# First phase regrouped: feature products, held tiles, scaling and g_dram stores work on a pair of row blocks and half the batch instead of one block and the whole batch

A Trainium2 kernel in Tile, reviewed for correctness before it was run.

## The reference

~~~python
import numpy as np
import jax
import jax.numpy as jnp
def _softmax(x, axis=-1):
    return jax.nn.softmax(x, axis=axis)
def _gelu(x):
    return jax.nn.gelu(x, approximate=True)
def _silu(x):
    return jax.nn.silu(x)
def _sigmoid(x):
    return jax.nn.sigmoid(x)
def _layernorm(x, axis=-1, eps=1e-5):
    m = jnp.mean(x, axis=axis, keepdims=True)
    v = jnp.var(x, axis=axis, keepdims=True)
    return (x - m) / jnp.sqrt(v + eps)
def _scatter_add(tgt, idx, src, axis=0):
    return tgt.at[idx].add(src)
def _segment_sum(src, seg, n):
    return jax.ops.segment_sum(src, seg, n)
kernel_name = 'mk_adj_resnorm_d1_adj_256_13a3ee'
def setup_inputs(seed: int = 0):
    np.random.seed(seed)
    _w = jnp.asarray
    def _rec_inputs():
        import jax
        import jax.numpy as jnp
        _gk = jax.random.key(seed)
        x = 7.22e-05 + 1 * jax.random.normal(jax.random.fold_in(_gk, 1), (8, 4096, 256), jnp.float32)
        _w = (1.0 + jnp.arange(4096, dtype=jnp.float32)) ** -0.5
        _w = _w / _w.mean()
        _pij = jnp.clip(0.00195312 * _w[:, None] * _w[None, :], 0.0, 1.0)
        _a = jax.random.uniform(jax.random.fold_in(_gk, 2), (4096, 4096)) < _pij
        _a = jnp.logical_or(_a, jnp.swapaxes(_a, -1, -2))
        _a = jnp.logical_or(_a, jnp.eye(4096, dtype=bool))
        _af = _a.astype(jnp.float32)
        _af = _af * jax.random.uniform(jax.random.fold_in(_gk, 3), (4096, 4096), jnp.float32, 0.05, 0.119748)
        adj = _af
        return x, adj
    x, adj = _rec_inputs()
    def _L0_gnn_setup():
        import jax, jax.numpy as jnp
        import numpy as np
        B, N, F_IN, F_OUT = (8, 4096, 256, 256)
        key = jax.random.key(seed)
        k1, k2, k3 = jax.random.split(key, 3)
        H = jax.random.normal(k1, (B, N, F_IN), dtype=jnp.float32)
        W = jax.random.normal(k2, (F_IN, F_OUT), dtype=jnp.float32) * (1.0 / np.sqrt(F_IN))
        A = jax.random.normal(k3, (N, N), dtype=jnp.float32) * (1.414 * np.sqrt(2.0 / (N + N)))
        return {'H': H, 'W': W, 'A': A}
    _L0_gnn_all = _L0_gnn_setup()
    _L0_gnn_in = {k: v for k, v in _L0_gnn_all.items() if k in ('W', )}
    del _L0_gnn_all
    return {
        "x": x,
        "adj": adj,
        "L0_gnn_W": _L0_gnn_in["W"],
    }
def reference(x, adj, L0_gnn_W):
    import jax
    import jax.numpy as jnp
    def _L0_gnn_ref(H, W, A):
        import jax, jax.numpy as jnp
        import numpy as np
        B, N, F_IN, F_OUT = (8, 4096, 256, 256)
        HW = jnp.einsum('bnf,fo->bno', H, W)
        A_norm = jax.nn.relu((A + A.T) * 0.5)
        D = jnp.sum(A_norm, axis=1)
        D_safe = jnp.where(D > 0, D, 1.0)
        d_inv_sqrt = jnp.where(D > 0, D_safe ** (-0.5), 0.0)
        DAD = d_inv_sqrt[:, None] * A_norm * d_inv_sqrt[None, :]
        L_norm = jnp.eye(N, dtype=H.dtype) - DAD
        out = jnp.einsum('nm,bmo->bno', L_norm, HW)
        return jax.nn.relu(out)
    x = _layernorm(x + _L0_gnn_ref(x, L0_gnn_W, adj), axis=-1)
    return x
~~~

## The kernel before

This version passed the check below.

Parts that the change does not touch are left out, as marked.

~~~python
from contextlib import ExitStack, nullcontext
import numpy as np
import concourse.bass as bass
import concourse.tile as tile
from concourse import mybir
from concourse.masks import make_identity
from concourse._compat import with_exitstack
F32 = mybir.dt.float32
AF = mybir.ActivationFunctionType
ALU = mybir.AluOpType
AX = mybir.AxisListType
BF16 = mybir.dt.bfloat16
I32 = mybir.dt.int32
U32 = mybir.dt.uint32
U8 = mybir.dt.uint8
UNITS = [
    (
        [(6, 6), (4, 14), (4, 28), (4, 20), (2, 34), (2, 12), (0, 0), (2, 4)],
        [(66, 2, 42), (204, 2, 24), (131, 2, 38), (37, 2, 40), (14, 2, 26), (13, 2, 0), (107, 2, 18), (30, 2, 32), (151, 2, 2)],
        (2, 36),
        [1, 20, 14, 15, 7, 9, 3, 10, 4, 13, 16, 8, 21, 0, 5, 11, 18, 12, 19, 2, 17, 6],
        4,
# ... lines 23 to 145 left out
SEQ = [*range(1, 10), 0, *range(10, 16)]
HUBS = [2] * 16
# ... lines 148 to 155 left out
):
    nc = tc.nc
    B, N, F = x.shape
    FO = w.shape[1]
    P = 128
    S = 512
    A = S // P
    NS = N // S
    NB = N // P
    FC = F // P
    G = B * FO
    NU = NB // 2
    Q = 64
    E = 32
    QU = P // E
    NE = 2 * QU
    HOLD = 10
    RING = 12
    TAIL = 4
    EPS = 1e-5
    FIRST = NE + 7
    NM = max(FIRST, *(len(kinds) for _, kinds, *_ in UNITS))
    NC = G // S
    M1 = NB + 1
    L = P // 2
    T = 2
    BLOCKS = [[1, NB - 2], *([T * u, T * u + 1] for u in range(1, NU - 1)), [NB - 1]]
    ALONE = 3
    def blocks(u):
        return len(BLOCKS[u])
    def woven(w):
        return 0 < w < NB // T - 1
    def rows_of(ap, m, bs=slice(None)):
        if not woven(m // T):
            return ap[bs, m * P : (m + 1) * P, :].rearrange("b p f -> p b f")
        return pair_of(ap, m // T, bs)[:, :, m % T, :]
    def pair_of(ap, w, bs):
        return ap[bs, w * T * P : (w + 1) * T * P, :].rearrange("b (p t) f -> p b t f", t=T)
    def firsts(u):
# ... lines 195 to 213 left out
    const = ctx.enter_context(tc.tile_pool(name="const", bufs=1))
    dram = ctx.enter_context(tc.tile_pool(name="dram", bufs=1, space=bass.MemoryType.DRAM))
    ident = const.tile([P, P], F32, name="ident")
    make_identity(nc, ident)
    w_sb = const.tile([P, FC, FO], F32, name="w_sb")
    nc.scalar.dma_start(w_sb, w.rearrange("(c p) o -> p c o", p=P))
    uses = const.tile([P, NB, N // E], U8, name="uses")
    part = const.tile([P, NB, NS], F32, name="part")
    neg_half = const.tile([P, NB], F32, name="neg_half")
    nc.vector.memset(neg_half, -0.5)
    e = const.tile([P, NB], F32, name="e")
    r = const.tile([P, NB], F32, name="r")
    minus_r = const.tile([P, NB], F32, name="minus_r")
    a_dram = dram.tile([NS * N + 1, S], F32, name="a_dram")
    g_dram = dram.tile([N + 1, G], F32, name="g_dram")
    psum = ctx.enter_context(tc.tile_pool(name="psum", bufs=4, space=bass.MemoryType.PSUM))
    ipool = ctx.enter_context(tc.tile_pool(name="ipool", bufs=2))
    zero = ipool.tile([NB, P], F32, tag="wide_0", name="zero", bufs=1)
    nc.vector.memset(zero, 0.0)
    nc.scalar.dma_start(a_dram[NS * N :, :].rearrange("o (k q) -> (o k) q", q=P), zero[:A])
    nc.scalar.dma_start(g_dram[N : N + 1, :].rearrange("o (k q) -> (o k) q", q=P), zero[: G // P])
    def region(i, j):
        return a_dram[(i * NS + j) * S : (i * NS + j + 1) * S, :].rearrange("(p a) s -> p a s", a=A)
    lower = const.tile([P, P], BF16, name="lower")
    ones = const.tile([P, P], BF16, name="ones")
# ... lines 239 to 242 left out
    iota_q = const.tile([P, P], BF16, name="iota_q")
# ... lines 244 to 246 left out
    iota_p = const.tile([P, 1], F32, name="iota_p")
# ... lines 248 to 250 left out
    jval = const.tile([P, NB], F32, name="jval")
# ... lines 252 to 254 left out
    carry = const.tile([P, NM, M1], BF16, name="carry")
    nc.vector.memset(carry, 1.0)
    nc.vector.memset(carry[:, :, 0:1], 0.0)
    NT = NE + NM
# ... lines 259 to 291 left out
    tables = const.tile([P, ends[-1]], I32, name="tables")
# ... lines 293 to 301 left out
    own = const.tile([P, NE, 2], F32, name="own")
# ... lines 303 to 306 left out
    over = const.tile([P, NU], F32, name="over")
    kinds_in = [const.tile([P, NM, M1], BF16, name=f"kinds_in_{n}") for n in range(2)]
    ahead_of = [const.tile([P, NM, M1], BF16, name=f"ahead_of_{n}") for n in range(2)]
# ... lines 310 to 312 left out
    def wide(k, name):
        return ipool.tile([P, NM, NB], F32, tag=name, name=f"{name}_{k}", bufs=1)
    def match(n, u, pat, k, masks, by):
# ... lines 316 to 324 left out
        best = ipool.tile([P, NB], F32, tag="best", name=f"best_{u}_{n}", bufs=1)
# ... lines 326 to 339 left out
    def patterns(u):
        def t(shape, name, dtype=F32, **kw):
            return ipool.tile(shape, dtype, tag=name, name=f"{name}_{u}", **kw)
        def weave(out, pairs_of, by):
            nc.vector.scalar_tensor_tensor(out, pairs_of[:, :, 1], by, pairs_of[:, :, 0], ALU.mult, ALU.add)
        used = wide(f"used_{u}", "wide_0").rearrange("p k m -> p (k m)")[:, : NE * NB]
# ... lines 346 to 374 left out
    def ranks(n, k, q):
        nc.tensor.matmul(
            q, lhsT=ones, rhs=ahead_of[n][:, :k], start=True, stop=False, skip_group_check=True
        )
        nc.tensor.matmul(
            q[:, :, :NB],
            lhsT=lower,
            rhs=kinds_in[n][:, :k, 1:],
            start=False,
            stop=True,
            skip_group_check=True,
        )
    def count(u, q):
        k = NE + firsts(u)
        ranks(0, k, q[:, : k * M1].rearrange("p (k m) -> p k m", m=M1))
    def place(u, q):
        pat, code = plan[u]
        n = firsts(u)
        k, kk = NE + n, len(UNITS[u][1])
        q = q[:, : k * M1].rearrange("p (k m) -> p k m", m=M1)
        full = [P, k, NB]
# ... lines 396 to 402 left out
        def small(name):
            return ipool.tile([P, NM], F32, tag=name, name=f"{name}_{u}", bufs=1)
        left, begin = small("left"), small("begin")
        if n:
            nc.vector.tensor_tensor(begin[:, :n], q[:, NE:, NB], limit[:, u, NE:k], ALU.min)
        yield
        nc.vector.tensor_tensor(fits, fits, kinds_in[0][:, :k, 1:], ALU.mult)
        nc.vector.tensor_tensor(at, at, fits, ALU.mult)
        slot = ipool.tile([P, NB], F32, tag="slot", name=f"slot_{u}", bufs=3)
# ... lines 412 to 418 left out
        by = ipool.tile([P, NM], F32, tag="by", name=f"by_{u}", bufs=1)
        if kk:
            nc.vector.scalar_tensor_tensor(by[:, :kk], left[:, :kk], 0.0, weight[:, NM - kk :], ALU.is_gt, ALU.mult)
        yield
        taken = ipool.tile([P, NB], F32, tag="none", name=f"taken_{u}", bufs=1)
        nc.vector.tensor_scalar(taken, slot, 0.0, 512.0, ALU.is_gt, ALU.mult)
        open_ = ipool.tile([P, NB], I32, tag="open", name=f"open_{u}", bufs=1)
        nc.vector.tensor_add(open_, taken, code)
        match(1, u, open_, kk, beyond[:, u, NE : NE + kk], by[:, :kk])
        plan[u] = pat, slot, left, begin
    def count_more(u, q):
        k = len(UNITS[u][1])
        ranks(1, k, q[:, : k * M1].rearrange("p (k m) -> p k m", m=M1))
    def place_more(u, q):
        pat, slot, left, begin = plan[u]
        k = len(UNITS[u][1])
        q = q[:, : k * M1].rearrange("p (k m) -> p k m", m=M1)[:, :, :NB]
        full = [P, k, NB]
# ... lines 437 to 441 left out
        more = ipool.tile([P, NB], F32, tag="best", name=f"more_{u}", bufs=1)
        nc.vector.tensor_reduce(more, at.rearrange("p k m -> p m k"), AX.X, ALU.add)
        nc.vector.tensor_add(slot, slot, more)
        none = ipool.tile([P, NB], F32, tag="none", name=f"none2_{u}", bufs=1)
        nc.vector.tensor_scalar(none, slot, 0.0, None, ALU.is_equal)
        rest = ipool.tile([P, M1], BF16, tag="rest", name=f"rest_{u}", bufs=2)
        nc.vector.memset(rest[:, 0:1], 0.0)
        nc.vector.scalar_tensor_tensor(rest[:, 1:], pat, 0.0, none, ALU.is_gt, ALU.mult)
        before = ipool.tile([P, M1], BF16, tag="before", name=f"before_{u}", bufs=2)
# ... lines 451 to 453 left out
    def count_rest(u, q):
        _, rest, before = plan[u]
        nc.tensor.matmul(q, lhsT=ones, rhs=before, start=True, stop=False, skip_group_check=True)
        nc.tensor.matmul(
            q[:, :NB], lhsT=lower, rhs=rest[:, 1:], start=False, stop=True, skip_group_check=True
        )
    def place_rest(u, q):
        slot, rest, _ = plan[u]
        room, first = (n * L for n in UNITS[u][2])
        nc.vector.tensor_scalar(over[:, u : u + 1], q[:, NB : NB + 1], float(room), None, ALU.is_gt)
        fits = ipool.tile([P, NB], F32, tag="best", name=f"fits1_{u}", bufs=1)
        nc.vector.scalar_tensor_tensor(fits, q[:, :NB], float(room), rest[:, 1:], ALU.is_le, ALU.mult)
        pos = ipool.tile([P, NB], F32, tag="pos1", name=f"pos1_{u}", bufs=1)
# ... lines 467 to 469 left out
        ip = ipool.tile([P, NB], I32, tag="open", name=f"ip_{u}", bufs=1)
        nc.vector.tensor_scalar(ip, slot, -1.0, None, ALU.add)
        digit = ipool.tile([P, NB], I32, tag="digit", name=f"digit_{u}", bufs=1)
        at = ipool.tile([P, 2, NB], F32, tag="at", name=f"at_{u}", bufs=3)
# ... lines 474 to 478 left out
    def spread(u, hot, val):
        at, n = plan[u], tiles[u]
        plan[u] = hot, val
        for m in range(0, NB, NB // 4):
            ms = slice(m, m + NB // 4)
            nc.vector.tensor_tensor(
                hot[:, ms],
# ... lines 486 to 502 left out
        yield
        nc.vector.tensor_scalar(inn, inn, iota_p, None, ALU.mult)
    def collect(u, pl):
        hot, val = plan[u]
        for m in range(NB):
            nc.tensor.matmul(
                pl,
                lhsT=hot[:, m],
                rhs=val[:, m, :, : tiles[u]],
                start=(m == 0),
                stop=(m == NB - 1),
                skip_group_check=True,
            )
            yield
    def index(u, pl):
        t = tiles[u]
        def small(name, dtype=F32, bufs=1):
            return ipool.tile([P, tmax], dtype, tag=name, name=f"{name}_{u}", bufs=bufs)[:, :t]
        low, gi = small("low"), small("gi", U32, 3)
        nc.vector.tensor_scalar(low, pl[:, 1, :], float(N), None, ALU.add)
        nc.vector.scalar_tensor_tensor(gi, pl[:, 0, :], float(P), low, ALU.mult, ALU.add)
        four, at, ai = small("four", I32), small("row"), small("ai", U32, 3)
# ... lines 525 to 528 left out
        nc.vector.scalar_tensor_tensor(at, pl[:, 1, :], float(A), at, ALU.mult, ALU.add)
        ts = slice(tiles_at[u], tiles_at[u] + t)
        nc.vector.scalar_tensor_tensor(low, at, 0.0, offset_of[:, ts], ALU.is_lt, ALU.mult)
        nc.vector.tensor_scalar(at, at, float(NS * N), None, ALU.add)
        if u == 0:
            other = ipool.tile([P, t], U32, tag="other", name="other", bufs=1)
# ... lines 535 to 540 left out
        nc.vector.tensor_tensor(ai, at, low, ALU.add)
        plan[u] = (gi, ai, other) if u == 0 else (gi, ai)
    def run(steps):
        for _ in steps:
            pass
    with (
        tc.tile_pool(name="adj", bufs=4) as blocks_pool,
        tc.tile_pool(name="sym", bufs=3) as spool,
        tc.tile_pool(name="xin", bufs=2) as xpool,
        tc.tile_pool(name="stat1", bufs=2) as stat1,
        ExitStack() as holds,
    ):
        hpool = {
            m: holds.enter_context(tc.tile_pool(name=f"hold_{m}", bufs=1)) for m in range(NB - HOLD, NB)
        }
        strips = holds.enter_context(tc.tile_pool(name="strips", bufs=10))
        def load_adj(i, j):
            t = blocks_pool.tile([P, A, S], F32, tag="adj", name=f"adj_{i}_{j}")
            for w in range(A // T):
                lo = i * S + w * T * P
                order = "(p t) s -> p t s" if woven(lo // (T * P)) else "(t p) s -> p t s"
                nc.sync.dma_start(
                    t[:, w * T : (w + 1) * T], adj[lo : lo + T * P, j * S : (j + 1) * S].rearrange(order, t=T)
                )
            return t
        def columns(j, a):
            lo = a // T * T * P
            return slice(lo + a % T, lo + T * P, T) if woven((j * A + a) // T) else slice(a * P, (a + 1) * P)
        def symmetrise(i, j, tij, tji, sym):
            for a in range(A):
                pt = psum.tile([P, S], F32, tag="b0", name=f"tr_{i}_{j}_{a}")
                for c in range(A):
                    ins = nc.tensor.transpose(pt[:, c * P : (c + 1) * P], tji[:, c, columns(i, a)], ident)
                done_pe.append(ins.ins)
                ways = [woven(j * A // T + w) for w in range(A // T)]
                runs = [(0, S, ways[0])] if ways[0] == ways[1] else [(w * T * P, (w + 1) * T * P, ways[w]) for w in range(2)]
                for lo, hi, way in runs:
                    new, old, out_ = pt[:, lo:hi], tij[:, a, lo:hi], sym[:, a, lo:hi]
                    if way:
                        old = old.rearrange("p (w k t) -> p w t k", t=T, k=P)
# ... lines 581 to 583 left out
        def keep(i, j, sym, diag):
            nc.scalar.activation(sym, sym, AF.Relu, scale=0.5)
            rows = slice(i * A, (i + 1) * A)
            sums = stat1.tile([P, A, S // E], F32, tag="sums", name=f"sums_{i}_{j}", bufs=3)
            nc.vector.tensor_reduce(sums, sym.rearrange("p a (c q) -> p a c q", q=E), AX.X, ALU.add)
            ins = nc.gpsimd.tensor_scalar(
                uses[:, rows, j * S // E : (j + 1) * S // E], sums, 0.0, None, ALU.is_gt
            )
            flags.append(ins.ins)
            nc.vector.tensor_reduce(part[:, rows, j], sums, AX.X, ALU.add)
            nc.scalar.dma_start(region(i, j), sym)
            if i == j:
                for a in range(A):
                    nc.gpsimd.tensor_copy(diag[:, a, :], sym[:, a, a * P : (a + 1) * P])
        def degrees(i):
            ms = slice(i * A, (i + 1) * A)
            deg = stat1.tile([P, A], F32, tag="deg", name=f"deg_{i}")
            none = stat1.tile([P, A], F32, tag="none", name=f"none_{i}")
            nc.vector.tensor_reduce(deg, part[:, ms, :], AX.X, ALU.add)
            nc.vector.tensor_scalar(none, deg, 0.0, None, ALU.is_le)
            nc.vector.tensor_add(e[:, ms], deg, none)
            nc.gpsimd.tensor_tensor(r[:, ms], e[:, ms], neg_half[:, :A], ALU.pow)
            nc.vector.tensor_scalar(minus_r[:, ms], r[:, ms], -1.0, None, ALU.mult)
        def lower_diagonal(i, diag):
            ms = slice(i * A, (i + 1) * A)
            minus_e = stat1.tile([P, A], F32, tag="minus_e", name=f"minus_e_{i}")
            nc.vector.tensor_scalar(minus_e, e[:, ms], -1.0, None, ALU.mult)
            for a in range(A):
                nc.vector.scalar_tensor_tensor(
                    diag[:, a, :], ident, minus_e[:, a : a + 1], diag[:, a, :], ALU.mult, ALU.add
                )
                nc.gpsimd.dma_start(region(i, i)[:, a, a * P : (a + 1) * P], diag[:, a, :])
        held = {}
        lead = [psum.tile([P, S], F32, tag="b1", name=f"lead_{c}") for c in range(G // S)]
        done = []
        done_pe = []
        waiting = []
        loads = []
        def load(t, source):
            with tc.issue_after(loads[-1]) if loads else nullcontext():
                loads.append(nc.gpsimd.dma_start(t, source).ins)
        def fetch(m):
            t = strips.tile([P, P], F32, tag="strip", name=f"strip_{m}")
            load(t, region(m // A, 0)[:, m % A, :P])
            return t
        def multiply(m, g, strip):
            for c in range(G // S):
                nc.tensor.matmul(
                    lead[c],
                    lhsT=strip,
                    rhs=g[:, c * S : (c + 1) * S],
                    start=not done,
                    stop=len(done) == NB - 1,
                    skip_group_check=True,
                )
                yield
            done.append(m)
        def form(m, known, alone=False):
            H = B // 2
            xin = []
            for h in range(2):
                t = xpool.tile([P, H, F], F32, tag="xin", name=f"xin_{m}_{h}", bufs=3)
                source = rows_of(x, m, slice(h * H, (h + 1) * H))
                if alone:
                    load(t, source)
                else:
                    nc.sync.dma_start(t, source)
                xin.append(t)
            xt = xpool.tile([P, B, FC, P], F32, tag="xt", name=f"xt_{m}", bufs=1)
            for b in range(0, B, 2):
                pt = psum.tile([P, 2, FC, P], F32, tag="b0", name=f"xtr_{m}_{b}")
                for k in range(2):
                    for c in range(FC):
                        nc.tensor.transpose(pt[:, k, c, :], xin[b // H][:, b % H + k, c * P : (c + 1) * P], ident)
                nc.scalar.copy(xt[:, b : b + 2], pt)
                yield
            if known:
                g = xpool.tile([P, G], F32, tag="g", name=f"gt_{m}")
            else:
                g = hpool[m].tile([P, G], F32, name=f"held_{m}")
            for b in range(0, B, 2):
                pg = psum.tile([P, 2 * FO], F32, tag="b0", name=f"pg_{m}_{b}")
                for k in range(2):
                    for c in range(FC):
                        ins = nc.tensor.matmul(
                            pg[:, k * FO : (k + 1) * FO],
                            lhsT=xt[:, b + k, c, :],
                            rhs=w_sb[:, c, :],
                            start=(c == 0),
                            stop=(c == FC - 1),
                        )
                done_pe.append(ins.ins)
                to = g[:, b * FO : (b + 2) * FO]
                if known:
                    nc.scalar.mul(to, pg, r[:, m : m + 1])
                else:
                    nc.scalar.copy(to, pg)
                yield
            if known:
                nc.scalar.dma_start(g_dram[m * P : (m + 1) * P, :], g)
                waiting.append((m, g, fetch(m)))
            else:
                held[m] = g
        def release(m):
            g = held.pop(m)
            if m % 2:
                nc.vector.tensor_scalar(g, g, r[:, m : m + 1], None, ALU.mult)
            else:
                nc.scalar.mul(g, g, r[:, m : m + 1])
            nc.scalar.dma_start(g_dram[m * P : (m + 1) * P, :], g)
            waiting.append((m, g, fetch(m)))
        diags = {}
        def release_all(i):
            for m in range(i * A, (i + 1) * A):
                if m in held:
                    release(m)
            lower_diagonal(i, diags.pop(i))
        known, early = [], list(range(NB - HOLD, NB))
        def quota(i, j):
            if i in (2, 3) and j == i:
                return 0
            return int(j > i or i > 3)
        due = []
        def run_due(flush=False):
            for d in due:
                d[0] -= 1
            while due and (flush or due[0][0] <= 0):
                _, fn, args = due.pop(0)
                fn(*args)
        begun_lists = {}
        def more(u):
            next(begun_lists[u], None)
        def bank(u, name):
            return psum.tile([P, NM * M1], F32, tag="b0", name=f"{name}_{u}")
# ... lines 718 to 731 left out
        def collect_index(u):
            pl = psum.tile([P, 2, tiles[u]], F32, tag="b0", name=f"pl_{u}")
            run(collect(u, pl))
            index(u, pl)
        def begun_spread(u):
            hot = spool.tile([P, A, S], F32, tag="sym", name=f"hot_{u}")
            mixed = blocks_pool.tile([P, A, S], F32, tag="adj", name=f"mixed_{u}")
            n = NB * P
            yield from spread(
                u,
                hot.rearrange("p a s -> p (a s)")[:, : n // 2].bitcast(BF16).rearrange("p (m q) -> p m q", q=P),
                mixed.rearrange("p a s -> p (a s)")[:, : NB * tmax].bitcast(BF16).rearrange("p (m k t) -> p m k t", k=2, t=tmax),
            )
        for _ in form(early.pop(0), False):
            pass
        for i in range(NS):
            diag = stat1.tile([P, A, P], F32, tag="diag", name=f"diag_{i}")
            for j in range(i, NS):
                tij = load_adj(i, j)
                tji = load_adj(j, i) if j > i else tij
                parts = [(i, j, tij, tji)] + ([(j, i, tji, tij)] if j > i else [])
                parts = [(p, spool.tile([P, A, S], F32, tag="sym", name=f"sym_{p[0]}_{p[1]}")) for p in parts]
                beside = [multiply(*args) for args in waiting]
                waiting.clear()
                products = len(beside)
                for _ in range(quota(i, j)):
                    if known:
                        beside.append(form(known.pop(0), True, i >= 4))
                    elif early:
                        beside.append(form(early.pop(0), False))
                for p, sym in parts:
                    for _ in symmetrise(*p, sym):
                        pass
                if i == NS - 1:
                    release_all(i - 1)
                    beside = beside[products:] + beside[:products]
                for n, b in enumerate(beside):
                    with tc.issue_after(done_pe[-1]) if i == NS - 1 and n < 2 else nullcontext():
                        for _ in b:
                            pass
                for (rows, cols, _, _), sym in parts:
                    keep(rows, cols, sym, diag)
                    run_due()
            degrees(i)
            diags[i] = diag
            if i != NS - 2:
                release_all(i)
            known += range(i * A, min((i + 1) * A, NB - HOLD))
            if i == 1:
                first, second_, third, fourth, fifth = SEQ[:5]
                whole = [patterns, count_place, more, more, count_place_more, more, count_place_rest]
                for u, at in (first, 1), (second_, 8), (third, 15), (fourth, 22), (fifth, 29):
                    upto = 7 if u in SEQ[:3] else 6 if u == fourth else 4
                    due += [[at + k, fn, (u,)] for k, fn in list(zip((0, 2, 3, 3, 5, 6, 8), whole))[:upto]]
                for u, at in (first, 15), (second_, 28):
                    pieces = begun_spread(u)
                    due += [[at + k, next, (pieces, None)] for k in range(5)]
                    due.append([at + 5, collect_index, (u,)])
            due.sort(key=lambda d: d[0])
        run_due(True)
        for m in known:
            for _ in form(m, True):
                pass
        for args in sorted(waiting, key=lambda args: args[0] >= NB - HOLD):
            for _ in multiply(*args):
                pass
    def evict(i, py, ypool):
        y = ypool.tile([P, B, FO], F32, tag="y", name=f"y_{i}", bufs=1)
        for c in range(G // S):
            nc.scalar.activation(
# ... lines 802 to 810 left out
    def statistics(i, z, stat, tag=""):
        n = z.shape[1]
        stats = stat.tile([P, n, 6], F32, tag=f"stats{n}", name=f"stats_{i}{tag}")
        mv = stat.tile([P, n, 2], F32, tag=f"mv{n}", name=f"mv_{i}{tag}")
        rstd = stat.tile([P, n], F32, tag=f"rstd{n}", name=f"rstd_{i}{tag}")
        for b in range(n):
            nc.vector.bn_stats(stats[:, b, :], z[:, b, :])
        for b in range(n):
            nc.vector.bn_aggr(mv[:, b, :], stats[:, b, :])
        nc.vector.tensor_scalar(rstd, mv[:, :, 1], EPS, None, ALU.add)
        return mv, rstd
    def inverse_root(i, v, stat):
        n = v.shape[1]
        half = stat.tile([P, n], F32, tag="half", name=f"half_{i}")
        bits = stat.tile([P, n], I32, tag="bits", name=f"bits_{i}")
        root = stat.tile([P, n], F32, tag="root", name=f"root_{i}")
# ... lines 827 to 847 left out
    def steps_of(u):
        turns, reach, lag = UNITS[u][3:]
        def full(t, b):
            return [(t, None, b, 0, QU)]
        todo = {
            t: [(t, None, g // QU, g % QU, 1) for g in groups(halves[u][t][0])] for t in turns
        }
        assert sorted(todo) == list(range(tiles[u]))
        turn = {t: n for n, t in enumerate(turns)}
        rounds = []
        while any(todo.values()):
            near = [t for t in turns if todo[t]][:reach]
            cells = sorted((op for t in near for op in todo[t]), key=lambda op: turn[op[0]] + lag * op[2])
            step = [op for j in range(QU) for op in [op for op in cells if op[3] == j][:1]]
            for op in step:
                todo[op[0]].remove(op)
            rounds.append(step)
        n = len(rounds)
        opens = next((q for q, step in enumerate(rounds) if any(op[2] for op in step)), n)
        closes = max(q for q, step in enumerate(rounds) if any(not op[2] for op in step))
        more = range(1, HUBS[u])
        at = {q: [] for q in range(n + 1)}
        at[0].append(full(-1, 0))
        for h in more:
            at[h * (closes + 1) // HUBS[u]].append(full(-1 - h, 0))
        if blocks(u) == 2:
            at[opens].append(full(-1, 1))
            behind = max(closes + 1, opens + 1)
            for h in more:
                at[behind + (h - 1) * (n - behind) // max(1, len(more) - 1) if behind < n else n].append(full(-1 - h, 1))
        return [step for q in range(n + 1) for step in at[q] + rounds[q : q + 1]]
    with (
        tc.tile_pool(name="res_0", bufs=1) as res_0,
        tc.tile_pool(name="res_1", bufs=1) as res_1,
        tc.tile_pool(name="ypool", bufs=2) as ypool,
        tc.tile_pool(name="rows", bufs=1) as apool,
        ExitStack() as gath,
    ):
        res = [
            pool.tile([P, T * B * F], F32, name=f"res{n}") for n, pool in enumerate((res_0, res_1))
        ]
        hubs = [
            gath.enter_context(tc.tile_pool(name=f"hub_{h}", bufs=1)).tile([P, G], F32, name=f"g_hub{h}")
            for h in range(max(HUBS))
        ]
        ring = [
            gath.enter_context(tc.tile_pool(name=f"gath_{k}", bufs=1)).tile([P, G], F32, name=f"g{k}")
            for k in range(RING)
        ]
        ring_rows = [apool.tile([P, 2 * P], F32, tag=f"a{k}", name=f"ga{k}") for k in range(RING)]
        hub_rows = [
            [apool.tile([P, 2 * P], F32, tag=f"h{h}{n}", name=f"gh{h}_{n}") for n in range(2)] for h in range(max(HUBS))
        ]
        lpool = gath.enter_context(tc.tile_pool(name="spread", bufs=1))
        stat = gath.enter_context(tc.tile_pool(name="stat", bufs=3))
        steps = [(u, step) for u in SEQ for step in steps_of(u)]
        order = list(dict.fromkeys((u, op[0]) for u, step in steps for op in step if op[0] >= 0))
        uses_left = {}
        for u, step in steps:
# ... lines 907 to 919 left out
        def load_hub_rows(u):
            for h in range(HUBS[u]):
                at = hub_rows[h][SEQ.index(u) % 2]
                n = blocks(u) if u else 1
                for b in range(0, blocks(u), n):
                    m = BLOCKS[u][b]
                    cols = slice(m % A * P, (m % A + n) * P)
                    with queue("pool"):
                        nc.gpsimd.dma_start(at[:, b * P : (b + n) * P], region(h // A, m // A)[:, h % A, cols])
                got[u, -1 - h] = (at, hubs[h], 2)
        def gather(u, t, k):
            who = owner(u, t)
            at, gt = ring_rows[k], ring[k]
            gi, *ais = plan[u]
            parts = [(a_views[who], ais[0], at[:, : a_views[who].shape[1]])]
            if u == 0 and who == 2:
                parts = [(a_views[0], ai, at[:, b * P : (b + 1) * P]) for b, ai in enumerate(ais)]
            for view, ai, to in parts:
                with queue("pool"):
                    nc.gpsimd.indirect_dma_start(
                        out=to,
                        out_offset=None,
                        in_=view,
                        in_offset=bass.IndirectOffsetOnAxis(ap=ai[:, t : t + 1], axis=0),
                    )
            with queue("pool"):
                nc.gpsimd.indirect_dma_start(
                    out=gt,
                    out_offset=None,
                    in_=g_dram,
                    in_offset=bass.IndirectOffsetOnAxis(ap=gi[:, t : t + 1], axis=0),
                    bounds_check=N - 1 if k in filled else N,
                    oob_is_err=False,
                )
            filled.add(k)
            slot_of[u, t] = k
            got[u, t] = (at, gt, who)
        def gather_ahead():
            nonlocal asked
            while free and asked < len(order):
                gather(*order[asked], free.pop(0))
                asked += 1
            if asked == len(order) and not drained:
                drained.append(True)
                with queue("pool"):
                    nc.gpsimd.drain()
        later = []
        def after(n, fn, *args):
            later.append((n, fn, args))
        def run_later(by):
            ready = [l for l in later if l[0] <= by]
            later[:] = [(n - by, fn, args) for n, fn, args in later if n > by]
            for _, fn, args in ready:
                fn(*args)
        H = B // 2
        xr = {}
        def views(u, tile_of):
            if u is not None and woven(u):
                z = tile_of.rearrange("p (b t f) -> p b t f", b=B, t=T)
                return [z[:, :, t, :] for t in range(T)]
            z = tile_of.rearrange("p (t b f) -> p t b f", b=B, t=T)
            return [z[:, t] for t in range(T)]
        def ask_rows(u, n, engine):
            tile_of = res[(SEQ.index(u) + 1) % 2]
            for b, m in enumerate(BLOCKS[u]):
                xr[m] = views(u, tile_of)[b]
            if woven(u):
                bs = slice(n * H, (n + 1) * H)
                engine.dma_start(tile_of.rearrange("p (b t f) -> p b t f", b=B, t=T)[:, bs], pair_of(x, u, bs))
            elif n < blocks(u):
                m = BLOCKS[u][n]
                engine.dma_start(xr[m], rows_of(x, m))
        xr[0] = views(None, res[0])[0]
        nc.sync.dma_start(xr[0], rows_of(x, 0))
        for n in range(2):
# ... lines 995 to 1006 left out
        def finish_last(i):
            z, banks = xr.pop(i), py.pop(i)
            y = ypool.tile([P, B, FO], F32, tag="y", name=f"y_{i}", bufs=1)
# ... lines 1010 to 1024 left out
            for c in range(len(parts) + 1):
# ... lines 1026 to 1040 left out
                shift = stat.tile([P, n], F32, tag="shift", name=f"shift_{c - 1}")
# ... lines 1042 to 1079 left out
        def put():
            if finished:
                to, z = finished.pop(0)
                with queue("sp"):
                    nc.sync.dma_start(to, z)
        def ask(u, n):
            with queue("act"):
                ask_rows(u, n, nc.scalar)
        ahead = {u: {k: SEQ[n + k] for k in (1, 2, 3, 4, 5) if n + k < NU} for n, u in enumerate(SEQ)}
        def prepare(u):
            if 2 in ahead[u]:
                v = ahead[u][2]
                in_turn(
                    run,
                    spread(
                        v,
                        lpool.tile([P, NB, P], BF16, tag="hot", name=f"hot_{v}", bufs=1),
                        lpool.tile([P, NB, 2, tmax], BF16, tag="val", name=f"val_{v}", bufs=1),
# ... lines 1098 to 1103 left out
        def lists(u, room):
            q0, q1, pr, pl = (psum.tile([P, S], F32, tag="b0", name=f"lists{k}_{u}") for k in range(4))
# ... lines 1106 to 1129 left out
        def thread(n=0):
# ... lines 1131 to 1134 left out
            if n:
                threads.clear()
        def in_turn(fn, *args):
            with queue("dve"):
                fn(*args)
# ... lines 1140 to 1157 left out
        for q, (u, step) in enumerate(steps):
# ... lines 1159 to 1180 left out
            for b in touched:
                if not py[BLOCKS[u][b]]:
                    py[BLOCKS[u][b]] = [
                        psum.tile([P, S], F32, tag=f"b{b}", name=f"py_{u}_{b}_{c}") for c in range(NC)
# ... lines 1185 to 1195 left out
            for n in range(NC):
                for k, op in enumerate(step):
                    c = (n + (flip ^ op[1]) * NC // 2) % NC if tiled else n
                    if tiled and n >= NC // 2 and k == 0:
                        with queue("pe"):
                            turn = nc.tensor.nop()
                        tc.add_manual_dep(
# ... lines 1203 to 1227 left out
    anyf = ipool.tile([P, 1], F32, tag="anyf", name="anyf")
    nc.vector.tensor_reduce(anyf, over, AX.X, ALU.max)
    anyi = ipool.tile([P, 1], I32, tag="anyi", name="anyi")
    nc.vector.tensor_copy(anyi, anyf)
    short = nc.values_load(anyi[0:1, 0:1], min_val=0, max_val=1)
    with tc.If(short > 0):
        with (
            tc.tile_pool(name="full", bufs=2) as full,
            tc.tile_pool(name="ypool3", bufs=2) as ypool,
            tc.tile_pool(name="stat3", bufs=3) as stat,
        ):
            for i in range(NB):
                lt = full.tile([P, NB, P], F32, tag="l", name=f"l_{i}", bufs=2)
# ... lines 1241 to 1244 left out
                py = [psum.tile([P, S], F32, tag="b0", name=f"pz_{i}_{c}") for c in range(G // S)]
                for m in range(NB):
                    gt = full.tile([P, G], F32, tag="g", name=f"gf_{i}_{m}", bufs=4)
# ... lines 1248 to 1257 left out
                z = full.tile([P, B, F], F32, tag="z", name=f"z_{i}")
# ... lines 1259 to 1262 left out
_INS = ["x", "adj", "L0_gnn_W"]
_OUTS = [((8, 4096, 256), "float32")]
def kernel(**inputs):
# ... lines 1266 to 1272 left out
    for name in _INS:
        a = _np.ascontiguousarray(inputs[name])
        arrays[f"in_{name}_dram"] = a
        args.append(nc.dram_tensor(f"in_{name}_dram", a.shape, _mybir.dt.from_np(a.dtype), kind="ExternalInput").ap())
    for i, (shape, dtype) in enumerate(_OUTS):
        dt = _mybir.dt.from_np(_np.dtype(dtype))
        args.append(nc.dram_tensor(f"out_{i}_dram", shape, dt, kind="ExternalOutput").ap())
# ... lines 1280 to 1285 left out
~~~

## The change

The change makes a pair of adjacent row blocks and half of the batch the unit of work in the first phase, where one row block and the full batch was the unit before. For woven pairs each x load then reads both rows of the pair in one contiguous run, and each product tile is stored to `g_dram` as a half-width block for both rows. The two adjacency strips of a pair are fetched once and shared by both halves of the batch. The four lead accumulators become two independent groups, each with its own count of finished blocks.

~~~diff
--- before.py
+++ after.py
@@ -549,10 +549,13 @@
         tc.tile_pool(name="xin", bufs=2) as xpool,
         tc.tile_pool(name="stat1", bufs=2) as stat1,
         ExitStack() as holds,
     ):
+        def halves_from(lo, hi):
+            return [(w, h) for w in range(lo // T, hi // T) for h in range(2)]
         hpool = {
-            m: holds.enter_context(tc.tile_pool(name=f"hold_{m}", bufs=1)) for m in range(NB - HOLD, NB)
+            key: holds.enter_context(tc.tile_pool(name=f"hold_{key[0]}_{key[1]}", bufs=1))
+            for key in halves_from(NB - HOLD, NB)
         }
         strips = holds.enter_context(tc.tile_pool(name="strips", bufs=10))
         def load_adj(i, j):
             t = blocks_pool.tile([P, A, S], F32, tag="adj", name=f"adj_{i}_{j}")
@@ -614,92 +617,111 @@
                 )
                 nc.gpsimd.dma_start(region(i, i)[:, a, a * P : (a + 1) * P], diag[:, a, :])
         held = {}
         lead = [psum.tile([P, S], F32, tag="b1", name=f"lead_{c}") for c in range(G // S)]
-        done = []
+        done = [0, 0]
         done_pe = []
         waiting = []
         loads = []
         def load(t, source):
             with tc.issue_after(loads[-1]) if loads else nullcontext():
                 loads.append(nc.gpsimd.dma_start(t, source).ins)
-        def fetch(m):
-            t = strips.tile([P, P], F32, tag="strip", name=f"strip_{m}")
-            load(t, region(m // A, 0)[:, m % A, :P])
-            return t
-        def multiply(m, g, strip):
-            for c in range(G // S):
-                nc.tensor.matmul(
-                    lead[c],
-                    lhsT=strip,
-                    rhs=g[:, c * S : (c + 1) * S],
-                    start=not done,
-                    stop=len(done) == NB - 1,
-                    skip_group_check=True,
-                )
+        strips_of = {}
+        def fetch(w):
+            if w not in strips_of:
+                strips_of[w] = []
+                for m in range(w * T, (w + 1) * T):
+                    t = strips.tile([P, P], F32, tag="strip", name=f"strip_{m}")
+                    load(t, region(m // A, 0)[:, m % A, :P])
+                    strips_of[w].append(t)
+            return strips_of[w]
+        HB = B // 2
+        HC = G // S // 2
+        def multiply(w, h, g, strips):
+            for t in range(T):
+                for c in range(HC):
+                    nc.tensor.matmul(
+                        lead[h * HC + c],
+                        lhsT=strips[t],
+                        rhs=g[:, t, c * S : (c + 1) * S],
+                        start=not done[h],
+                        stop=done[h] == NB - 1,
+                        skip_group_check=True,
+                    )
+                done[h] += 1
                 yield
-            done.append(m)
-        def form(m, known, alone=False):
-            H = B // 2
-            xin = []
-            for h in range(2):
-                t = xpool.tile([P, H, F], F32, tag="xin", name=f"xin_{m}_{h}", bufs=3)
-                source = rows_of(x, m, slice(h * H, (h + 1) * H))
+        def form(w, h, known, alone=False):
+            def ask(t, source):
                 if alone:
                     load(t, source)
                 else:
                     nc.sync.dma_start(t, source)
+            xin = []
+            for n in range(2):
+                t = xpool.tile([P, 2, T, F], F32, tag="xin", name=f"xin_{w}_{h}_{n}", bufs=3)
+                bs = slice(h * HB + 2 * n, h * HB + 2 * n + 2)
+                if woven(w):
+                    ask(t, pair_of(x, w, bs))
+                else:
+                    for k in range(T):
+                        ask(t[:, :, k, :], rows_of(x, w * T + k, bs))
                 xin.append(t)
-            xt = xpool.tile([P, B, FC, P], F32, tag="xt", name=f"xt_{m}", bufs=1)
-            for b in range(0, B, 2):
-                pt = psum.tile([P, 2, FC, P], F32, tag="b0", name=f"xtr_{m}_{b}")
+            xt = xpool.tile([P, T, HB, FC, P], F32, tag="xt", name=f"xt_{w}_{h}", bufs=1)
+            places = [(n, t) for n in range(2) for t in range(T)]
+            for n, t in places:
+                pt = psum.tile([P, 2, FC, P], F32, tag="b0", name=f"xtr_{w}_{h}_{n}_{t}")
                 for k in range(2):
                     for c in range(FC):
-                        nc.tensor.transpose(pt[:, k, c, :], xin[b // H][:, b % H + k, c * P : (c + 1) * P], ident)
-                nc.scalar.copy(xt[:, b : b + 2], pt)
+                        nc.tensor.transpose(pt[:, k, c, :], xin[n][:, k, t, c * P : (c + 1) * P], ident)
+                nc.scalar.copy(xt[:, t, 2 * n : 2 * n + 2], pt)
                 yield
+            shape = [P, T, HB * FO]
             if known:
-                g = xpool.tile([P, G], F32, tag="g", name=f"gt_{m}")
+                g = xpool.tile(shape, F32, tag="g", name=f"gt_{w}_{h}")
             else:
-                g = hpool[m].tile([P, G], F32, name=f"held_{m}")
-            for b in range(0, B, 2):
-                pg = psum.tile([P, 2 * FO], F32, tag="b0", name=f"pg_{m}_{b}")
+                g = hpool[w, h].tile(shape, F32, name=f"held_{w}_{h}")
+            for n, t in places:
+                pg = psum.tile([P, 2 * FO], F32, tag="b0", name=f"pg_{w}_{h}_{n}_{t}")
                 for k in range(2):
                     for c in range(FC):
                         ins = nc.tensor.matmul(
                             pg[:, k * FO : (k + 1) * FO],
-                            lhsT=xt[:, b + k, c, :],
+                            lhsT=xt[:, t, 2 * n + k, c, :],
                             rhs=w_sb[:, c, :],
                             start=(c == 0),
                             stop=(c == FC - 1),
                         )
                 done_pe.append(ins.ins)
-                to = g[:, b * FO : (b + 2) * FO]
+                to = g[:, t, 2 * n * FO : (2 * n + 2) * FO]
                 if known:
-                    nc.scalar.mul(to, pg, r[:, m : m + 1])
+                    nc.scalar.mul(to, pg, r[:, w * T + t : w * T + t + 1])
                 else:
                     nc.scalar.copy(to, pg)
                 yield
             if known:
-                nc.scalar.dma_start(g_dram[m * P : (m + 1) * P, :], g)
-                waiting.append((m, g, fetch(m)))
+                put_rows(w, h, g)
             else:
-                held[m] = g
-        def release(m):
-            g = held.pop(m)
-            if m % 2:
-                nc.vector.tensor_scalar(g, g, r[:, m : m + 1], None, ALU.mult)
-            else:
-                nc.scalar.mul(g, g, r[:, m : m + 1])
-            nc.scalar.dma_start(g_dram[m * P : (m + 1) * P, :], g)
-            waiting.append((m, g, fetch(m)))
+                held[w, h] = g
+        def put_rows(w, h, g):
+            to = g_dram[w * T * P : (w + 1) * T * P, h * HB * FO : (h + 1) * HB * FO]
+            nc.scalar.dma_start(to.rearrange("(t p) c -> p t c", t=T), g)
+            waiting.append((w, h, g, fetch(w)))
+        def release(w, h):
+            g = held.pop((w, h))
+            for t in range(T):
+                by = r[:, w * T + t : w * T + t + 1]
+                if h:
+                    nc.vector.tensor_scalar(g[:, t], g[:, t], by, None, ALU.mult)
+                else:
+                    nc.scalar.mul(g[:, t], g[:, t], by)
+            put_rows(w, h, g)
         diags = {}
         def release_all(i):
-            for m in range(i * A, (i + 1) * A):
-                if m in held:
-                    release(m)
+            for key in halves_from(i * A, (i + 1) * A):
+                if key in held:
+                    release(*key)
             lower_diagonal(i, diags.pop(i))
-        known, early = [], list(range(NB - HOLD, NB))
+        known, early = [], halves_from(NB - HOLD, NB)
         def quota(i, j):
             if i in (2, 3) and j == i:
                 return 0
             return int(j > i or i > 3)
@@ -741,9 +763,9 @@
                 u,
                 hot.rearrange("p a s -> p (a s)")[:, : n // 2].bitcast(BF16).rearrange("p (m q) -> p m q", q=P),
                 mixed.rearrange("p a s -> p (a s)")[:, : NB * tmax].bitcast(BF16).rearrange("p (m k t) -> p m k t", k=2, t=tmax),
             )
-        for _ in form(early.pop(0), False):
+        for _ in form(*early.pop(0), False):
             pass
         for i in range(NS):
             diag = stat1.tile([P, A, P], F32, tag="diag", name=f"diag_{i}")
             for j in range(i, NS):
@@ -755,11 +777,11 @@
                 waiting.clear()
                 products = len(beside)
                 for _ in range(quota(i, j)):
                     if known:
-                        beside.append(form(known.pop(0), True, i >= 4))
+                        beside.append(form(*known.pop(0), True, i >= 4))
                     elif early:
-                        beside.append(form(early.pop(0), False))
+                        beside.append(form(*early.pop(0), False))
                 for p, sym in parts:
                     for _ in symmetrise(*p, sym):
                         pass
                 if i == NS - 1:
@@ -775,9 +797,9 @@
             degrees(i)
             diags[i] = diag
             if i != NS - 2:
                 release_all(i)
-            known += range(i * A, min((i + 1) * A, NB - HOLD))
+            known += halves_from(i * A, min((i + 1) * A, NB - HOLD))
             if i == 1:
                 first, second_, third, fourth, fifth = SEQ[:5]
                 whole = [patterns, count_place, more, more, count_place_more, more, count_place_rest]
                 for u, at in (first, 1), (second_, 8), (third, 15), (fourth, 22), (fifth, 29):
@@ -788,12 +810,12 @@
                     due += [[at + k, next, (pieces, None)] for k in range(5)]
                     due.append([at + 5, collect_index, (u,)])
             due.sort(key=lambda d: d[0])
         run_due(True)
-        for m in known:
-            for _ in form(m, True):
+        for key in known:
+            for _ in form(*key, True):
                 pass
-        for args in sorted(waiting, key=lambda args: args[0] >= NB - HOLD):
+        for args in sorted(waiting, key=lambda args: args[0] * T >= NB - HOLD):
             for _ in multiply(*args):
                 pass
     def evict(i, py, ypool):
         y = ypool.tile([P, B, FO], F32, tag="y", name=f"y_{i}", bufs=1)
~~~

## The check

The check is the build for the chip, then a run in the instruction-level simulator with its race detector on. The run must end, and the outputs must be finite and agree with the reference within bounds. The ways it can end:

A. it passes
B. a data race: two accesses to the same memory (SBUF, PSUM or DRAM) that nothing orders, a PSUM bank conflict among them
C. a semaphore race: a wait that different increments can meet, or an increment or clear that is not ordered with a wait and can change what the wait sees
D. deadlock or hang: instructions wait on each other for ever, whether the build finds the cycle, the simulator stops, or the run times out
E. NaN or inf turns up in an output or on the way
F. wrong values: finite, but they differ from the reference by more than the check allows
G. a read of memory that was never written or still holds another tile's data, or an access out of bounds
H. the build refuses the kernel: no space, an operand or instruction that the hardware rules do not allow, or a check of the builder such as low-precision accumulation
I. the chip stops the program with an error

## The review, before the run

**Strip slots (least trusted).** `fetch(w)` now takes two `strips` slots at the first half and keeps them until `multiply(w, 1)`. The pool has `bufs=10`.
- Blocks are fetched in the order 0–19, 22, 23 (released after i=5), 20, 21, 24–27 (released inside i=7), 28–31.
- At the tail the live strips belong to w=10 (2), w=12 and 13 (4), and w=14 and 15 (4). That is exactly 10.
- The last four need the slots of w=9 and w=11. Their last readers are `multiply(9,1)` at (6,7) and `multiply(11,*)` at (6,6), all traced earlier.
- No strip is read after ten later ones have been created: w=10 sits at positions 22 and 23, and the last position is 31.
- The `issue_after(loads[-1])` chain follows code order. No strip load waits on a product whose inputs come later in the chain.

**Work counts.**
- `halves_from(22, 32)` gives 10 keys. One is formed before the loop, seven in i=0 and two in i=1, so all exist before the first release at i=5.
- Known keys arrive 4 per i for i=0..4, then 2 at i=5. For i=6 and 7 the range is empty, since `range(12, 11)` and `range(14, 11)` yield nothing.
- The quotas consume them as 4, 4, 4, 4, 3, 2, 1 over i=1..7, which is 22. `known` is empty at the end.

**Lead accumulation.**
- `done[h]` rises once per t, after both c. `start=not done[h]` therefore holds for both banks of a half on the first block only.
- 16 pairs × 2 = 32 blocks per half, so `done[h] == NB - 1` is true on the last block only.
- `lead[h * HC + c]` with HC=2 takes columns h·1024 + c·512, which match `g[:, t, c * S : (c + 1) * S]`. Each lead tile has its own bank.

**Layouts.**
- `pair_of` puts row w·256 + 2p + t at lane p. `rows_of` and `load_adj` use the same map for woven blocks; w=0 and w=15 take the plain branch.
- Batch h·4 + 2n + k goes from `xin[n][:, k, t]` to `xt[:, t, 2n + k]` to columns (2n + k)·FO of `g[:, t]`.
- `to.rearrange("(t p) c -> p t c", t=T)` writes row (2w + t)·128 + p, as before. Both halves cover all 2048 columns.
- Every element of `xt` and `g` is written: 2 n × 2 t × 512 columns.

**Scale.** `r[:, w * T + t : w * T + t + 1]` is ready, because keys join `known` after `degrees(i)`. `release_all(6)` runs in i=7, after `degrees(6)`.

**Strip data in DRAM.** `region(m // A, 0)` is stored during i=0. The corrected diagonal of block 0 is written by `release_all(0)`, before `fetch(0)` at (1,2). Fetching the second block of a pair earlier reads nothing unfinished.

**DRAM overlap.** The two column halves of a row group interleave in `g_dram` but share no byte. `lower_diagonal` already makes interleaved disjoint stores. The gathers read the Tile-tracked `g_dram`, so they wait for both halves.

**Space.** `xin` is 4 KiB, `xt` 8 KiB, `g` 8 KiB, and there are ten held tiles of 8 KiB, all as before. PSUM still uses four `b0` and four `b1` banks, and `pt` and `pg` are 512 fp32, one bank each.

**Other reuse.** `g` has two slots. `form(10,1)` is traced before `multiply(10,0)`, but `g(9,1)` was already consumed at (6,7). `xt` with one slot and `xin` with three keep the earlier pattern. `places` finishes `xin[0]` before `xin[1]`.

**DMA shapes.** A woven x load is p, b and a merged 512-element run; `ask_rows` already uses this pattern. The path through `load` on GpSimd is new for `pair_of`, but it neither casts nor transposes.

**Names.** The parameter `w` hides the weight argument inside `form`, which reads only `w_sb`. The parameter `strips` hides the pool only in `multiply`. The local `ask` does not leave `form`. The final sort uses `args[0] * T`, so it compares block numbers.

**Numerics.** Everything stays fp32; only the order of the lead sum changes slightly.

Chances: A 0.88, B 0.03, C 0.01, D 0.03, E 0.01, F 0.02, G 0.01, H 0.01, I 0.00.
Forecast: A

## The result

The version passed the check. It also gave the right result on a Trainium2 chip.

## Why

**Strip slots.** A pair now takes two slots of `strips` at its first half and keeps them until its second half is multiplied, while the pool stays at `bufs=10`. By the quotas the blocks are fetched in the order 0–19, 22, 23, 20, 21, 24–27, 28–31. The tightest point is `release_all(7)`, which fetches blocks 28–31. Those four take the slots of pairs 9 and 11. Their last readers, `multiply(11, *)` at (6,6) and `multiply(9, 1)` at (6,7), come earlier in the code, so the waiter stands after its holders. Pairs 10 and 12–15 then fill the ten slots exactly. With nine slots, one of those fetches would need a slot of pair 10, whose last product comes later, in the closing loop. Whether that would only delay or would lock up is not settled (not run).

**One fetch per pair.** `if w not in strips_of:` makes both halves use the same two tiles. Without it, the second half would take two more slots and the count above would no longer hold (not run).

**The lead sums.** The four banks are now two groups. `start=not done[h]` must be true for both banks of a half on that half's first block. It is, because `done[h] += 1` stands after the loop over `c`. Inside that loop, the second bank would have had no starting matmul, and its sum would have rested on whatever written-bits the bank held (not run). Each half sees 16 pairs of 2 blocks, 32 in all, so `stop=done[h] == NB - 1` falls on its last block. One shared counter would have started only one half's banks (not run).

**Which row is in which lane.** For a woven pair, `pair_of` puts row 256·w + 2p + t at lane p, place t. `load_adj` uses the same order for the strip, so `strips[t]` and `g[:, t, ...]` agree lane by lane. Pairs 0 and 15 take the plain branch in both. The store `to.rearrange("(t p) c -> p t c", t=T)` writes g row (2w + t)·128 + p, which is what the old one-block store wrote. Writing `(p t)` there would have left the lead sums right and permuted the rows that the later gathers take (not run).

**Batch and columns.** Batch 4h + 2n + k passes through `xin[n][:, k, t, ...]`, `xt[:, t, 2 * n + k, c, :]` and columns of `g[:, t]`. Bank `lead[h * HC + c]` with HC = 2 takes columns 1024·h + 512·c, the same place as before. All of `xt` and `g` is written before it is read.

**Work list.** The ten early keys are formed by the end of i=1, and the first release comes after i=5. The 22 known keys are taken as 4, 4, 4, 4, 3, 2, 1. Keys join `known` only after `degrees(i)`, so `r` is ready for the scaling.

**DRAM.** The two halves of one pair store disjoint columns of `g_dram`. The strips read `region(m // A, 0)`, stored during i=0, with block 0's diagonal corrected in `release_all(0)` before the first fetch.

**Space.** `xin`, `xt`, `g` and the ten held tiles keep their sizes of 4, 8, 8 and 8 KiB, and the PSUM tags keep their four banks each.

The pass confirms the whole but isolates none of these points. No variant was run, and the evidence says nothing of speed.

## On a chip

A simulator pass may leave open whether PSUM's written-bits, which on silicon keep the state an earlier kernel left (the Trainium skill, "PSUM — Partial Sum Buffer"), are cleared everywhere they must be; here each lead bank starts with `start=not done[h]`, and the reported Trainium2 run gave the right result. Whether the half-width stores and paired loads are faster on the chip rests on nothing shown.

## The review in hindsight

The forecast was right. The step that decided it was the strip count: the review listed the fetch order, found "exactly 10" live tiles at the tail, and placed the last readers of the reused slots, "`multiply(9,1)` at (6,7) and `multiply(11,*)` at (6,6)", before the fetches that need them. That was the one resource whose lifetime grew while its size stayed the same.

The second useful step was reading the place of `done[h] += 1` against the loop over `c`, which shows that both banks of a half get their start. Following one row index from load to strip to store closed the wrong-values case.

No real flaw stands out. The review did not say what a shortage of strip slots would have done, a delay or a deadlock, and the run does not settle it either.

## What to carry to other kernels

When the unit of work is regrouped, recount every pool whose tiles now live longer, even if no tile size changed, and place each reused slot's last reader before the fetch that needs it. When one accumulation counter is split into several, check that the start flag is true on the first write of each bank and that the count rises only after all banks of the group were served. Follow one row and one batch index through load, compute and store, since a changed interleave has to agree on both sides of a matmul and with every later reader of the stored rows.
